# A change to a kernel

A Trainium2 kernel in Tile for eight cores. Each change is traced through the code before it is run; then its result is given, and at the end why.

## The inputs

From the reference program:

~~~python
kernel_name = 'mk_audio_tower_d1_tok_audfeat768_r4_b19ad9'
~~~

The reference program's inputs, by name, type and shape, before any split over the cores:

~~~text
x: bfloat16 [32, 125, 192]
L0_tok_w: bfloat16 [192, 1]
L0_tok_b: bfloat16 [1]
L0_attn_w_qkv: bfloat16 [576, 192]
L0_attn_b_qkv: bfloat16 [576]
L0_attn_w_proj: bfloat16 [192, 192]
L0_attn_b_proj: bfloat16 [192]
L0_attn_sw_qkv: bfloat16 [576]
L0_attn_sw_proj: bfloat16 [192]
L0_attn_s_a1: bfloat16 [1]
L0_attn_s_attn: bfloat16 [1]
L0_attn_s_a2: bfloat16 [1]
L0_attn_s_a3: bfloat16 [1]
L0_ffn_scale: bfloat16 [192]
L0_ffn_gate_w: bfloat16 [16, 192]
L0_ffn_gate_b: bfloat16 [16]
L0_ffn_w1: bfloat16 [16, 192, 384]
L0_ffn_b1: bfloat16 [16, 384]
L0_ffn_w2: bfloat16 [16, 192, 192]
L0_ffn_b2: bfloat16 [16, 192]
~~~

## The kernel

This version passes the check below. Parts that the changes do not touch are left out, as marked.

~~~python
import contextlib
import ml_dtypes
import numpy as np
import concourse.bass as bass
from concourse import mybir
BF = mybir.dt.bfloat16
F16 = mybir.dt.float16
F32 = mybir.dt.float32
I8 = mybir.dt.int8
I16 = mybir.dt.int16
U16 = mybir.dt.uint16
I32 = mybir.dt.int32
ALU = mybir.AluOpType
ACT = mybir.ActivationFunctionType
AX = mybir.AxisListType
NB, N, C, KEEP = 4, 125, 192, 88
H, DH = 12, 16
E, TOPK, INTER = 16, 4, 192
G, GB = 2, 2
T = GB * KEEP
HW = 96
NT = -(-GB * H * KEEP // 128)
C0 = 0.35815147
ALPHA, LIMIT, EPS = 1.702, 7.0, 1e-5
# ... lines 25 to 30 stand in the diff
    x = ins["x"]
    V, S, P, PE = nc.vector, nc.scalar, nc.gpsimd, nc.tensor
    def const(name, arr, dt):
        np_dt = {BF: ml_dtypes.bfloat16, F32: np.float32}[dt]
        return nc.inline_tensor(np.ascontiguousarray(arr).astype(np_dt), name=name)
    negt = np.where(np.arange(N)[None, :] < np.arange(N)[:, None], -1e-30, 0.0)
    headmask = np.zeros((128, 6))
    for h in range(6):
        headmask[16 * h : 16 * h + 16, h] = 1
    linone = np.zeros((2, E * INTER))
    linone[1] = 1
    f32pack = np.zeros((128, 128 + N + 6))
    f32pack[:, :128] = np.eye(128)
    f32pack[:N, 128 : 128 + N] = negt
    f32pack[:, 128 + N :] = headmask
    d_f32 = const("c_f32", f32pack, F32)
    d_iota = const("c_iota", np.broadcast_to(np.arange(KEEP), (N, KEEP)), BF)
    d_ones = const("c_ones", np.ones((1, 4 * T)), BF)
    d_onesf = const("c_onesf", np.ones((1, 4 * T)), F32)
    d_linone = const("c_linone", linone.reshape(1, -1), BF)
# ... lines 51 to 57 stand in the diff
    ):
        head = contextlib.ExitStack()
        hp = head.enter_context(tc.sbuf_pool(name="head", bufs=1))
        marks = {}
        def after(a, b):
            info = mybir.DependencyInfo(mybir.DependencyClass.NoSync, mybir.DependencyReason.DATA)
            tc.add_manual_dep(a.ins, b.ins.name, info, reason="issue order")
        flip = [0]
        def ps(shape, dt=F32, name="ps", g=None):
            if g is None:
                flip[0] ^= 1
                g = flip[0]
            return (pp0, pp1)[g].tile(shape, dt, name=name, tag="ps")
        blk = contextlib.ExitStack()
        blk.enter_context(tc.block(schedule_with_timeline_sim=True))
        xs = hp.tile([N, NB, C], BF, name="xs")
        nc.sync.dma_start(xs[:], x.rearrange("b t c -> t b c"))
        wtok = hp.tile([N, C], BF, name="wtok")
        nc.scalar.dma_start(wtok[:], ins["L0_tok_w"].rearrange("c o -> o c").broadcast_to([N, C]))
        scal = cp.tile([128, 5], BF, name="scal")
        nc.scalar.dma_start(scal[:, 4:5], ins["L0_tok_b"][None, :].broadcast_to([128, 1]))
        cf = cp.tile([128, 128 + N + 6], F32, name="cf")
        nc.sync.dma_start(cf[:], d_f32[:])
        identf = cf[:, 0:128]
# ... lines 82 to 87 left out
        wr = hp.tile([HW, 8, C], BF, name="wr")
# ... lines 89 to 91 left out
        with nc.allow_non_contiguous_dma(reason="small parameter columns"):
# ... lines 93 to 96 left out
            P.dma_start(scal[:, 0:1], ins["L0_attn_s_a1"][None, :].broadcast_to([128, 1]))
            P.dma_start(pcol[:, 1, 0:6], pm(ins["L0_attn_b_qkv"]))
            P.dma_start(scal[:, 2:3], ins["L0_attn_s_a2"][None, :].broadcast_to([128, 1]))
# ... lines 100 to 104 left out
        Q = [cp.tile([HW, 2 * 1360], BF, name=f"Q{g}") for g in range(G)]
        VB = [cp.tile([KEEP, GB, 12 * HW], F16, name=f"VB{g}") for g in range(G)]
        ohp = hp.tile([N, NB, 3 * KEEP], BF, name="ohp")
        xlT = cp.tile([HW, 2, NB * KEEP], BF, name="xlT")
        oT = cp.tile([HW + 1, G, 2, T], BF, name="oT")
        tT = cp.tile([HW + 1, G, 2, T], BF, name="tT")
        tF = cp.tile([HW + 1, G, 2, T], F32, name="tF")
        epst = cp.tile([128, 3], F32, name="epst")
# ... lines 113 to 120 left out
        hz = cp.tile([128, 512], BF, name="hz")
        V.memset(hz[:], 0.0)
        hot = ap_.tile([128, 512], F32, name="hot", tag="y1")
        def heat(w, src, n, behind=None):
            for _ in range(n):
                i = PE.matmul(hot[:, 0 : src.shape[-1]], lhsT=w, rhs=src, start=True, stop=True)
                if behind is not None:
                    after(i, behind)
# ... lines 129 to 162 left out
        identb = cp.tile([128, 128], BF, name="identb")
        V.tensor_copy(identb[:], identf)
        identh = cp.tile([128, 128], F16, name="identh")
# ... lines 166 to 177 left out
        wt = cp.tile([HW + 1, 2, 4 * C], BF, name="wt")
        bsw = cp.tile([HW, 8], F32, name="bsw")
        def quant(k0, k1):
            ks_ = slice(k0, k1)
            for j in range(k0, k1):
                S.activation(w8[:, j, :], wr[:, j, :], ACT.Copy, scale=rsw[:, j : j + 1])
# ... lines 184 to 187 left out
            V.tensor_tensor(bsw[:, ks_], pcol[:, 1, ks_], rsw[:, ks_], ALU.mult)
            if k0:
                V.tensor_scalar(bsw[:, ks_], bsw[:, ks_], rs2[0:HW], None, ALU.mult)
            V.tensor_copy(wi[:, ks_, 0, HW], bsw[:, ks_])
            V.tensor_tensor(wi[:, ks_, 1, HW], bsw[:, ks_], wi[:, ks_, 0, HW], ALU.subtract)
            n = k1 - k0
            for z in range(2):
                pw_ = ps([HW + 1, n, HW], BF, "pw")
                for j in range(n):
                    PE.transpose(pw_[:, j, :], wi[:, k0 + j, z, :], identb[0:HW, 0:HW])
                dst = wt[:, z, k0 * HW : k1 * HW].rearrange("c (p k) -> c p k", k=n)
                src = pw_[:].rearrange("c k p -> c p k")
                if z:
                    V.tensor_copy(dst, src)
                else:
                    S.copy(dst, src)
        quant(0, 6)
        heat(hz[:, 0:128], hz[:], 16)
        s1, sa, s2, s3 = (sf[:, i : i + 1] for i in range(4))
        rs1, rsa, rs2, rs3 = (rs[:, i : i + 1] for i in range(4))
        dv = cp.tile([128, 24], F32, name="dv")
        iv = cp.tile([128, 3], I32, name="iv")
        cell = lambda i: dv[:, i : i + 1]
        def ts(*a):
            P.tensor_scalar(*a, ALU.mult, ALU.mult)
# ... lines 213 to 216 left out
        ts(cell(2), rsa, 0.96963238 / C0, 1.0)
        ts(cell(3), rsa, rsa, 1.0 / C0)
        ts(cell(20), sa, 64.0, 1.0)
        ks = cell(20)
        ts(cell(19), s1, rs2, 0.5)
        osc = cell(19)
        swq = cp.tile([HW, 4], BF, name="swq")
        with nc.allow_non_contiguous_dma(reason="small parameter columns"):
# ... lines 225 to 230 stand in the diff
            ph_ = ps([HW, 2, T], F32, "gxh")
            pl_ = ps([HW, 2, T], F32, "gxl")
            for z in range(2):
# ... lines 234 to 246 stand in the diff
            pz = ps([KEEP, 2, C], F32, "gh")
            for z in range(2):
                for i in range(GB):
                    b = g * GB + i
                    o = KEEP * (1 - i) + z
                    PE.matmul(
                        pz[:, z, :], lhsT=ohp[:, b, o : o + 2 * KEEP - z : 2], rhs=xs[:, b, :], start=i == 0, stop=i == GB - 1
                    )
            S.copy(hs[:, g], pz[:])
# ... lines 256 to 260 left out
        V.tensor_tensor(cell(10), cell(4), cell(7), ALU.add)
        V.tensor_tensor(dv[:, 11:13], dv[:, 5:7], dv[:, 8:10], ALU.subtract)
        n0_, bI, cI = cell(10), cell(11), cell(12)
        V.reciprocal(cell(13), n0_)
        ts(cell(14), cell(13), -1.0, 1.0)
        nrx0 = cell(14)
        P.tensor_scalar(cell(15), cell(13), 0.5, -0.5, ALU.mult, ALU.add)
        qoff = cell(15)
        ts(cell(16), n0_, -30.0, 1.0)
        negL = cell(16)
        ts(cell(17), bI, 0.5, 1.0)
        ts(cell(18), cell(17), cell(17), -1.0)
        P.tensor_tensor(cell(18), cell(18), cI, ALU.add)
        ts(cell(18), cell(18), ks, ks)
        cc = cell(18)
        ts(cell(17), cell(17), ks, 1.0)
        bh = cell(17)
        rsc = hp.tile([KEEP, 2, C], BF, name="rsc")
        nc.scalar.dma_start(rsc[:, 0, :], ins["L0_attn_sw_qkv"][None, 2 * C : 3 * C].broadcast_to([KEEP, C]))
        nc.scalar.dma_start(rsc[:, 1, :], ins["L0_attn_sw_proj"][None, :].broadcast_to([KEEP, C]))
        rsf = cp.tile([KEEP, 2, C], F32, name="rsf")
        ts(rsf[:, 0, :], rsc[:, 0, :], rs1[0:KEEP], 1.0)
        ts(rsf[:, 1, :], rsc[:, 1, :], rs3[0:KEEP], s2[0:KEEP])
        for c0, c1 in ((528, 672), (1200, 1360), (1888, 2032), (2560, 2624)):
            P.memset(Q[1][:, c0:c1], 0.0)
        P.memset(VB[1][:], 0.0)
        gw = cp.tile([E, 2, HW + 1], BF, name="gw")
        fs1 = cp.tile([HW + 1, 2], F32, name="fs1")
        gwT = cp.tile([HW + 1, 2, E], F32, name="gwT")
        w1t = cp.tile([HW + 1, 2, 2, E * INTER], BF, name="w1t")
        w2 = cp.tile([128, 24, C], BF, name="w2")
        b2t = cp.tile([E, C], BF, name="b2t")
        def moe_weights():
# ... lines 294 to 306 left out
            for q in range(2):
                sl = slice(8 * q, 8 * q + 8)
# ... lines 309 to 321 left out
        res = [cp.tile([KEEP, 2, C], BF, name=f"res{g}") for g in range(G)]
        fwT = [cp.tile([E, T], BF, name=f"fwT{g}") for g in range(G)]
        fwD = [nc.dram_tensor(f"fwD{g}", [E, T], BF) for g in range(G)]
        base_ = [None] * G
        warm = cp.tile([128, 1], F32, name="warm")
        D = [{} for _ in range(G)]
        def wtile(g, shape, dt, name, tag=None):
            return wpool.tile(list(shape), dt, name=f"{name}_{g}", tag=f"{tag or name}_{g}")
        def qkv(g):
            g0 = g * T
            qk = [ps([HW, 2, T], F32, "pqk", g=g) for _ in range(2)]
            for j in range(2):
                for zo in range(2):
                    c0 = j * C + zo * HW
                    mm = [(wt[:, zi, c0 : c0 + HW], xnT[:, zi, g0 : g0 + T]) for zi in range(2)]
# ... lines 337 to 340 left out
            for j in range(2):
                for zo in range(2):
# ... lines 343 to 345 left out
                    else:
                        V.tensor_scalar(q8[:, j, zo, :], qk[j][:, zo, :], scl[:, jz : jz + 1], None, ALU.mult)
            kT = wtile(g, [HW, 2, T], BF, "kT")
            P.tensor_copy(kT[:], q8[:, 1])
            src = q8[:, 0].rearrange("p z (b t) -> p z b t", t=KEEP)
            for h in (4, 5, 0, 1, 2, 3):
                o = KEEP * h
                dst = Q[g][:].rearrange("p (z w) -> p z w", w=1360)[:, :, 0:1344]
                dst = dst.rearrange("p z (b v) -> p z b v", v=672)[:, :, :, o : o + KEEP]
                if h < 4:
                    V.tensor_scalar(dst, src, hmask[0:HW, h : h + 1], None, ALU.mult)
                else:
                    P.tensor_scalar(dst, src, hmask[0:HW, h : h + 1], 1.0, ALU.mult, ALU.mult)
            D[g]["kT"] = kT
        def scores(g):
            kT = D[g]["kT"]
            t16 = wtile(g, [128, NT, KEEP], I16, "t16")
            contrib = [[] for _ in range(NT)]
            for i in range(GB):
                for zo in range(2):
                    ts0 = (1056 * i + 528 * zo) // 128
                    for k in range(5):
                        c0 = 1344 * zo + 640 * i + 128 * k
                        contrib[ts0 + k].append((Q[g][:, c0 : c0 + 128], kT[:, zo, KEEP * i : KEEP * i + KEEP]))
            for t0, n in ((0, 4), (4, 4), (8, 5), (13, 4)):
                pss = ps([128, 5, KEEP], F32, "pss", g=g)
                for k in range(n):
                    cl = contrib[t0 + k]
                    for ci, (l, r) in enumerate(cl):
                        PE.matmul(pss[:, k, :], lhsT=l, rhs=r, start=ci == 0, stop=ci == len(cl) - 1)
                S.activation(t16[:, t0 : t0 + n, :], pss[:, 0:n, :], ACT.Copy, scale=cq)
            tl = lambda name, dt=BF, shape=(128, NT, KEEP), tag=None: wtile(g, shape, dt, name, tag)
            d = D[g]
            d["t16"] = t16
            d["t"] = tl("t")
            d["m1"] = tl("m1", BF, (128, NT, 44))
            d["m2"] = tl("m2", BF, (128, NT, 22))
            d["mx"] = tl("mx", BF, (128, NT))
            d["mx4"] = tl("mx4", BF, (128, NT, 4))
            d["xi"] = tl("xi")
            d["q"] = tl("q", I16)
# ... lines 387 to 392 stand in the diff
        def values(g):
            g0 = g * T
            pv = ps([KEEP, GB, C], F32, "pv", g=g)
            for i in range(GB):
                c0 = g0 + i * KEEP
                mm = [(xnT[:, zi, c0 : c0 + KEEP], wt[:, zi, 2 * C : 3 * C]) for zi in range(2)]
                mm += [(xlT[:, zi, c0 : c0 + KEEP], wt[0:HW, zi, 2 * C : 3 * C]) for zi in range(2)]
                for k, (l, r) in enumerate(mm):
                    PE.matmul(pv[:, i, :], lhsT=l, rhs=r, start=k == 0, stop=k == 3)
            v8 = wtile(g, [KEEP, GB, C], I8, "v8")
            V.tensor_tensor(v8[:], pv[:], rsf[:, None, 0, :].broadcast_to([KEEP, GB, C]), ALU.mult)
            vb = VB[g]
            for zo in range(2):
                blk = vb[:, :, zo * 576 : zo * 576 + 576]
                src = v8[:, :, zo * HW : zo * HW + HW].rearrange("p b (h d) -> p b h d", d=16)
                dst = blk[:, :, 0:560].rearrange("p b (h w) -> p b h w", w=112)[:, :, :, 0:16]
                P.tensor_copy(dst, src[:, :, 0:5, :])
# ... lines 410 to 643 stand in the diff
                ccx.remote_dma_broadcast_einops(
                    ev[g][:],
                    res[g][:].rearrange("p b c -> p (b c)"),
                    remote_sem=recv,
                    repeat="R p f -> S p R f",
                )
                ccx.wait_inc(recv, 16, acquire=[ev[g][:]])
        def store(g):
            ov = out.rearrange("(r g b) t c -> g r (b t) c", g=G, b=GB)[g].rearrange("r (q z) c -> q r (z c)", z=2)
            for r0, eng in ((0, nc.sync), (4, nc.scalar)):
# ... lines 654 to 733 stand in the diff
            for g in range(G):
                store(g)
~~~

## The check

Each version is built for the chip and then run in the instruction-level simulator with its race detector on. The run must end, and the outputs must be finite and agree with the reference within bounds. A version can fail by a data race, a semaphore race, a deadlock, NaN or inf, wrong values, a read of memory that it has not written, or a refusal by the build. The simulator fills memory that was never written with NaN and refuses most reads of bytes that still belong to an earlier tile. Tile gives a tile its slot at its first write; tiles of one tag take their slots in the order in which the code first writes them, while other ready work may be reordered; a deadlock over slots is found when the kernel is built.

## Change 1, to the kernel above

~~~diff
--- before.py
+++ after.py
@@ -25,6 +25,57 @@
 SILU_CAP = ALPHA * LIMIT / (1.0 + float(np.exp(-ALPHA * LIMIT)))
 def input_shard_spec():
     return {"x": (("core_a", "core_b", "hbm"), None, None)}
+class Plan:
+    SAME, CROSS, HOLD = 0.1, 0.2, 0.15
+    def __init__(self):
+        self.ops = []
+        self.up_last = None
+        self.first_up = 1 << 30
+        self.started = False
+    def add(self, eng, dur, deps, fn, prio, ready=0.0, after=None):
+        self.ops.append((eng, dur, list(deps), fn, prio, ready, after))
+        return len(self.ops) - 1
+    def order(self):
+        ops = self.ops
+        tail = [0.0] * len(ops)
+        for i in reversed(range(len(ops))):
+            for d in ops[i][2]:
+                tail[d] = max(tail[d], tail[i] + ops[i][1])
+        free, end, todo, out = {}, {}, set(range(len(ops))), []
+        while todo:
+            cand = []
+            for i in todo:
+                eng, dur, deps, _, prio, ready, after = ops[i]
+                if any(d not in end for d in deps) or (after and after[0] not in end):
+                    continue
+                t = max(ready, free.get(eng, 0.0))
+                for d in deps:
+                    t = max(t, end[d] + (self.SAME if ops[d][0] == eng else self.CROSS))
+                if after:
+                    t = max(t, end[after[0]] + after[1])
+                cand.append((t, i))
+            t0, i0 = min(cand)
+            eng = ops[i0][0]
+            t, i = min(
+                ((t, i) for t, i in cand if ops[i][0] == eng and t <= t0 + self.HOLD),
+                key=lambda c: (ops[c[1]][4], -tail[c[1]], c[1]),
+            )
+            end[i] = free[eng] = t + ops[i][1]
+            todo.remove(i)
+            out.append((t, i))
+        out.sort(key=lambda c: (c[0], c[1]))
+        return out, end
+    def emit(self, filler, warm_from):
+        out, end = self.order()
+        pe = None
+        for t, i in out:
+            if self.ops[i][0] == "E":
+                if pe is not None and t > warm_from and not self.started:
+                    for _ in range(int((t - max(pe, warm_from) - 0.1) / 0.23)):
+                        filler()
+                pe = end[i]
+                self.started = self.started or i == self.first_up
+            self.ops[i][3]()
 def kernel(tc, ins, outs):
     nc = tc.nc
     out = outs[0]
@@ -51,7 +102,7 @@
     with (
         tc.sbuf_pool(name="const", bufs=1) as cp,
         tc.sbuf_pool(name="work", bufs=1) as wpool,
-        tc.sbuf_pool(name="moe", bufs=3) as mp,
+        tc.sbuf_pool(name="moe", bufs=6) as mp,
         tc.psum_pool(name="ps0", bufs=3) as pp0,
         tc.psum_pool(name="ps1", bufs=3) as pp1,
         tc.psum_pool(name="acc", bufs=1) as ap_,
@@ -225,6 +276,7 @@
             nc.scalar.dma_start(swq[:], col(ins["L0_attn_sw_qkv"][0 : 2 * C]))
         scl = cp.tile([HW, 4], F32, name="scl")
         ts(scl[:], swq[:], rs1[0:HW], 1.0)
+        i_gx = []
         hs = cp.tile([KEEP, G, 2, C], BF, name="hs")
         for g in range(G):
             gt = slice(g * T, g * T + T)
@@ -234,13 +286,14 @@
                 for i in range(GB):
                     b = g * GB + i
                     for dst, src in ((ph_, xh), (pl_, xl)):
-                        PE.matmul(
+                        i_ = PE.matmul(
                             dst[:, z, i * KEEP : i * KEEP + KEEP],
                             lhsT=src[:, b, z * HW : z * HW + HW],
                             rhs=ohp[:, b, KEEP : 2 * KEEP],
                             start=True,
                             stop=True,
                         )
+            i_gx.append(i_)
             S.copy(xnT[0:HW, :, gt], ph_[:])
             V.tensor_copy(xlT[:, :, gt], pl_[:])
         def gather_h(g):
@@ -387,6 +440,7 @@
             d["pb"] = tl("pb", I16)
             d["y2"] = tl("y2", F32)
             d["e"] = tl("e", F16)
+            d["zz"] = t16.bitcast(F16) if hasattr(t16, "bitcast") else t16[:].bitcast(F16)
             d["sm"] = tl("sm", F32, (128, NT))
             d["si4"] = tl("si4", F16, (128, NT, 4))
             d["lw"] = d["y2"]
@@ -410,234 +464,307 @@
                 P.tensor_copy(blk[:, :, 560:576], src[:, :, 5, :])
         v4 = lambda ap: ap.rearrange("p n (a c) -> p n a c", c=4)
         flat = lambda ap: ap.rearrange("p n m -> p (n m)")
-        def softmax(g, n0, n1):
+        def softmax(g, n0, n1, t_ready, prio):
             n = n1 - n0
             d = {k: v[:, n0:n1] for k, v in D[g].items() if k not in ("kT", "hold")}
+            h_ = D[g]["hold"]
             b4 = lambda m: m[:, :, None, :].broadcast_to([128, n, 22, 4])
             t, m1, m2, mx, mx4, xi, q, pb = (d[k] for k in ("t", "m1", "m2", "mx", "mx4", "xi", "q", "pb"))
-            V.tensor_scalar(t, d["t16"], -128.0, 127.0, ALU.max, ALU.min)
-            V.tensor_tensor(m1, t[:, :, 0:44], t[:, :, 44:88], ALU.max)
-            V.tensor_tensor(m2, m1[:, :, 0:22], m1[:, :, 22:44], ALU.max)
-            V.tensor_reduce(mx, m2, AX.X, ALU.max)
-            V.tensor_copy(mx4, mx[:, :, None].broadcast_to([128, n, 4]))
-            V.tensor_tensor(v4(xi), v4(t), b4(mx4), ALU.subtract)
-            V.tensor_scalar(xi, xi, negL, None, ALU.max)
-            S.activation(q, xi, ACT.Identity, bias=qoff, scale=nrx0)
-            V.tensor_scalar(t, q, n0_, None, ALU.mult)
-            V.tensor_tensor(t, xi, t, ALU.add)
-            P.tensor_scalar(pb, q, -128.0, 16256.0, ALU.mult, ALU.add)
-            S.activation(d["y2"], t, ACT.Square, bias=bh, scale=ks)
             e, m3, m4 = d["e"], m1.bitcast(F16), m2.bitcast(F16)
-            V.scalar_tensor_tensor(flat(e), flat(d["y2"]), cc, flat(pb.bitcast(BF)), ALU.add, ALU.mult)
-            V.tensor_tensor(m3, e[:, :, 0:44], e[:, :, 44:88], ALU.add)
-            V.tensor_tensor(m4, m3[:, :, 0:22], m3[:, :, 22:44], ALU.add)
-            V.tensor_reduce(d["sm"], m4, AX.X, ALU.add)
-            V.reciprocal(d["sm"], d["sm"])
-            V.tensor_scalar(d["si4"], d["sm"][:, :, None].broadcast_to([128, n, 4]), 2.0**14, None, ALU.mult)
-            w = xi.bitcast(F16)
-            V.tensor_tensor(v4(w), v4(e), b4(d["si4"]), ALU.mult)
-            S.activation(d["lw"], w, ACT.Ln, scale=2.0**-14, bias=epst[:, 1:2])
-            ra = q.bitcast(U16)
-            marks[f"exp{g}"] = ra
-            S.activation(ra, d["lw"], ACT.Exp, scale=-1.0)
-            y = t.bitcast(F16)
-            V.tensor_scalar(y, ra, 4.0 / 3.0, None, ALU.mult)
-            V.tensor_scalar(pb.bitcast(U16), y.bitcast(U16), 0x7C00, 0x7C00, ALU.bitwise_and, ALU.bitwise_xor)
-            if "PT" not in D[g]["hold"]:
-                D[g]["hold"]["PT"] = wtile(g, [KEEP, NT * 128], F16, "PT")
-            PT = D[g]["hold"]["PT"]
+            w, ra, y = xi.bitcast(F16), q.bitcast(U16), t.bitcast(F16)
+            f = n / 8
+            if "PT" not in h_:
+                h_["PT"] = wtile(g, [KEEP, NT * 128], F16, "PT")
+            PT = h_["PT"]
+            def chain(dep, *steps, ready=0.0):
+                for eng, dur, fn in steps:
+                    dep = plan.add(eng, dur, [dep] if dep is not None else [], fn, prio, ready)
+                return dep
+            c = chain(
+                None,
+                ("V", 0.25 * f, lambda: V.tensor_scalar(t, d["t16"], -128.0, 127.0, ALU.max, ALU.min)),
+                ("V", 0.25 * f, lambda: V.tensor_tensor(m1, t[:, :, 0:44], t[:, :, 44:88], ALU.max)),
+                ("V", 0.16 * f, lambda: V.tensor_tensor(m2, m1[:, :, 0:22], m1[:, :, 22:44], ALU.max)),
+                ("V", 0.25 * f, lambda: V.tensor_reduce(mx, m2, AX.X, ALU.max)),
+                ("V", 0.1, lambda: V.tensor_copy(mx4, mx[:, :, None].broadcast_to([128, n, 4]))),
+                ("V", 0.43 * f, lambda: V.tensor_tensor(v4(xi), v4(t), b4(mx4), ALU.subtract)),
+                ("V", 0.31 * f, lambda: V.tensor_scalar(xi, xi, negL, None, ALU.max)),
+                ("A", 0.87 * f, lambda: S.activation(q, xi, ACT.Identity, bias=qoff, scale=nrx0)),
+                ready=t_ready,
+            )
+            c2 = chain(
+                c,
+                ("P", 0.81 * f, lambda: P.tensor_scalar(t, q, n0_, 1.0, ALU.mult, ALU.mult)),
+                ("V", 0.44 * f, lambda: V.tensor_tensor(t, xi, t, ALU.add)),
+                ("A", 0.87 * f, lambda: S.activation(d["y2"], t, ACT.Square, bias=bh, scale=ks)),
+                ("P", 0.81 * f, lambda: P.tensor_scalar(d["zz"], d["y2"], 1.0, cc, ALU.mult, ALU.add)),
+            )
+            c3 = plan.add("P", 0.74 * f, [c], lambda: P.tensor_scalar(pb, q, -128.0, 16256.0, ALU.mult, ALU.add), prio + 0.5)
+            c = plan.add("V", 0.44 * f, [c2, c3], lambda: V.tensor_tensor(e, d["zz"], pb.bitcast(BF), ALU.mult), prio)
+            c = chain(
+                c,
+                ("V", 0.25 * f, lambda: V.tensor_tensor(m3, e[:, :, 0:44], e[:, :, 44:88], ALU.add)),
+                ("V", 0.16 * f, lambda: V.tensor_tensor(m4, m3[:, :, 0:22], m3[:, :, 22:44], ALU.add)),
+                ("V", 0.25 * f, lambda: V.tensor_reduce(d["sm"], m4, AX.X, ALU.add)),
+                ("V", 0.12, lambda: V.reciprocal(d["sm"], d["sm"])),
+                ("V", 0.1, lambda: V.tensor_scalar(d["si4"], d["sm"][:, :, None].broadcast_to([128, n, 4]), 2.0**14, None, ALU.mult)),
+                ("V", 0.44 * f, lambda: V.tensor_tensor(v4(w), v4(e), b4(d["si4"]), ALU.mult)),
+                ("A", 0.76 * f, lambda: S.activation(d["lw"], w, ACT.Ln, scale=2.0**-14, bias=epst[:, 1:2])),
+                ("A", 0.67 * f, lambda: S.activation(ra, d["lw"], ACT.Exp, scale=-1.0)),
+            )
+            cx = c
+            c = chain(
+                c,
+                ("V", 0.25 * f, lambda: V.tensor_scalar(y, ra, 4.0 / 3.0, None, ALU.mult)),
+                ("V", 0.25 * f, lambda: V.tensor_scalar(pb.bitcast(U16), y.bitcast(U16), 0x7C00, 0x7C00, ALU.bitwise_and, ALU.bitwise_xor)),
+            )
+            outs_ = []
             for t0 in range(0, n, 8):
                 m = min(8, n - t0)
-                pt = ps([KEEP, 8, 128], F16, "pt", g=g)
-                for k in range(m):
-                    i_pt = PE.transpose(pt[:, k, :], pb[:, t0 + k, :].bitcast(F16), identh[:])
-                dst = PT[:, (n0 + t0) * 128 : (n0 + t0 + m) * 128].rearrange("p (n c) -> p n c", c=128)
+                hold = {}
+                def tr(t0=t0, m=m, hold=hold):
+                    pt = hold["pt"] = ps([KEEP, 8, 128], F16, "pt", g=g)
+                    for k in range(m):
+                        PE.transpose(pt[:, k, :], pb[:, t0 + k, :].bitcast(F16), identh[:])
+                def cp_(t0=t0, m=m, hold=hold):
+                    dst = PT[:, (n0 + t0) * 128 : (n0 + t0 + m) * 128].rearrange("p (n c) -> p n c", c=128)
+                    (S.copy if n0 == 0 else V.tensor_copy)(dst, hold["pt"][:, 0:m, :])
+                i = plan.add("E", 0.06 * m, [c], tr, prio)
                 if n0 == 0:
-                    S.copy(dst, pt[:, 0:m, :])
+                    outs_.append(plan.add("A", 0.9, [i], cp_, prio))
                 else:
-                    V.tensor_copy(dst, pt[:, 0:m, :])
-            D[g]["hold"]["i_pt"] = i_pt
-        def mix(g):
+                    outs_.append(plan.add("V", 0.6 if m == 8 else 0.13, [i], cp_, prio))
+            h_.setdefault("ptdone", []).extend(outs_)
+            h_.setdefault("expdone", []).append(cx)
+        def mix(g, prio):
             h_ = D[g]["hold"]
             PT, vb = h_["PT"], VB[g]
-            po = ps([HW, 2, T], F32, "po", g=g)
-            for i in range(GB):
-                for h in range(12):
-                    r0 = i * 1056 + h * 88
-                    i_po = PE.matmul(
-                        po[:, h // 6, KEEP * i : KEEP * i + KEEP],
-                        lhsT=vb[:, i, h * HW : h * HW + HW],
-                        rhs=PT[:, r0 : r0 + 88],
-                        start=h % 6 == 0,
-                        stop=h % 6 == 5,
-                    )
             o8 = wtile(g, [HW, 2, T], I8, "o8")
-            S.activation(o8[:], po[:], ACT.Copy, scale=osc[0:HW])
-            V.tensor_copy(oT[0:HW, g], o8[:])
-            pj = ps([KEEP, 2, C], F32, "pj", g=g)
-            for z in range(2):
-                for zi in range(2):
-                    i_pj = PE.matmul(
-                        pj[:, z, :], lhsT=oT[:, g, zi, z::2], rhs=wt[:, zi, 3 * C : 4 * C], start=zi == 0, stop=zi == 1
-                    )
-            h_["i_po"], h_["i_pj"] = i_po, i_pj
             a8 = wtile(g, [KEEP, 2, C], I8, "a8")
-            V.tensor_tensor(a8[:], pj[:], rsf[:, None, 1, :].broadcast_to([KEEP, 2, C]), ALU.mult)
             h1 = wtile(g, [KEEP, 2, C], F32, "h1")
-            V.scalar_tensor_tensor(h1[:], a8[:], s3[0:KEEP], hs[:, g], ALU.mult, ALU.add)
             st2 = wtile(g, [KEEP, 2, 6], F32, "st2")
             mv2 = wtile(g, [KEEP, 2, 2], F32, "mv2")
-            for i in range(2):
-                V.bn_stats(st2[:, i, :], h1[:, i, :])
-                V.bn_aggr(mv2[:, i, :], st2[:, i, :])
             h_["h1"], h_["mv2"] = h1, mv2
             h_["sm2"] = wtile(g, [KEEP, 4, 2], F32, "sm2")
             h_["tn"] = wtile(g, [KEEP, 2, C], F32, "tn")
-        def rstd_act(g):
+            def av():
+                po = h_["po"] = ps([HW, 2, T], F32, "po", g=g)
+                for i in range(GB):
+                    for h in range(12):
+                        r0 = i * 1056 + h * 88
+                        PE.matmul(
+                            po[:, h // 6, KEEP * i : KEEP * i + KEEP],
+                            lhsT=vb[:, i, h * HW : h * HW + HW],
+                            rhs=PT[:, r0 : r0 + 88],
+                            start=h % 6 == 0,
+                            stop=h % 6 == 5,
+                        )
+            def proj():
+                pj = h_["pj"] = ps([KEEP, 2, C], F32, "pj", g=g)
+                for z in range(2):
+                    for zi in range(2):
+                        PE.matmul(
+                            pj[:, z, :], lhsT=oT[:, g, zi, z::2], rhs=wt[:, zi, 3 * C : 4 * C], start=zi == 0, stop=zi == 1
+                        )
+            A = lambda eng, dur, deps, fn: plan.add(eng, dur, deps, fn, prio)
+            i = A("E", 1.17, h_["ptdone"], av)
+            i = A("A", 0.44, [i], lambda: S.activation(o8[:], h_["po"][:], ACT.Copy, scale=osc[0:HW]))
+            i = A("V", 0.25, [i], lambda: V.tensor_copy(oT[0:HW, g], o8[:]))
+            i = A("E", 0.38, [i], proj)
+            i = A("V", 0.47, [i], lambda: V.tensor_tensor(a8[:], h_["pj"][:], rsf[:, None, 1, :].broadcast_to([KEEP, 2, C]), ALU.mult))
+            i = A("V", 0.53, [i], lambda: V.scalar_tensor_tensor(h1[:], a8[:], s3[0:KEEP], hs[:, g], ALU.mult, ALU.add))
+            j = []
+            for k in range(2):
+                b_ = A("V", 0.27, [i], lambda k=k: V.bn_stats(st2[:, k, :], h1[:, k, :]))
+                j.append(A("V", 0.08, [b_], lambda k=k: V.bn_aggr(mv2[:, k, :], st2[:, k, :])))
+            h_["stat"] = j
+        def rstd_act(g, prio):
             h_ = D[g]["hold"]
             tsc, r1, _, _ = (h_["sm2"][:, k, :] for k in range(4))
             var = h_["mv2"][:, :, 1]
-            S.activation(tsc, var, ACT.Ln, scale=1.0 + EPS, bias=epst[0:KEEP, 2:3])
-            S.activation(tsc, tsc, ACT.Exp, scale=-0.5)
-            S.activation(r1, var, ACT.Ln, bias=epst[0:KEEP, 0:1])
-            S.activation(r1, r1, ACT.Exp, scale=-0.5)
-            return r1
-        def rstd_newton(g):
+            i = plan.add("A", 0.19, h_["stat"], lambda: S.activation(tsc, var, ACT.Ln, scale=1.0 + EPS, bias=epst[0:KEEP, 2:3]), prio)
+            i = plan.add("A", 0.12, [i], lambda: S.activation(tsc, tsc, ACT.Exp, scale=-0.5), prio)
+            j = plan.add("A", 0.19, h_["stat"], lambda: S.activation(r1, var, ACT.Ln, bias=epst[0:KEEP, 0:1]), prio + 0.2)
+            j = plan.add("A", 0.12, [j], lambda: S.activation(r1, r1, ACT.Exp, scale=-0.5), prio + 0.2)
+            h_["tsc"], h_["r1"] = i, j
+        def rstd_newton(g, prio):
             h_ = D[g]["hold"]
             var = h_["mv2"][:, :, 1]
             vv = wtile(g, [KEEP, 2, 2], F32, "vv")
             ri = wtile(g, [KEEP, 2, 2], I32, "ri")
             nw = wtile(g, [KEEP, 2, 2], F32, "nw")
             rr = h_["sm2"][:, 0:2, :]
-            V.tensor_scalar(vv[:, 0, :], var, 1.0 + EPS, EPS * EPS, ALU.mult, ALU.add)
-            V.tensor_scalar(vv[:, 1, :], var, EPS, None, ALU.add)
-            V.tensor_scalar(ri[:], vv[:].bitcast(I32), 1, None, ALU.logical_shift_right)
-            V.tensor_scalar(rr.bitcast(I32), ri[:], -1.0, float(0x5F3759DF), ALU.mult, ALU.add)
+            A = lambda deps, fn: plan.add("V", 0.07, deps, fn, prio)
+            i0 = A(h_["stat"], lambda: V.tensor_scalar(vv[:, 0, :], var, 1.0 + EPS, EPS * EPS, ALU.mult, ALU.add))
+            i = A(h_["stat"], lambda: V.tensor_scalar(vv[:, 1, :], var, EPS, None, ALU.add))
+            i = A([i0, i], lambda: V.tensor_scalar(ri[:], vv[:].bitcast(I32), 1, None, ALU.logical_shift_right))
+            i = A([i], lambda: V.tensor_scalar(rr.bitcast(I32), ri[:], -1.0, float(0x5F3759DF), ALU.mult, ALU.add))
             for _ in range(3):
-                V.scalar_tensor_tensor(nw[:], rr, -0.5, rr, ALU.mult, ALU.mult)
-                yield
-                V.tensor_tensor(nw[:], nw[:], vv[:], ALU.mult)
-                yield
-                V.scalar_tensor_tensor(rr, nw[:], 1.5, rr, ALU.add, ALU.mult)
-                yield
-        def norm(g):
+                i = A([i], lambda: V.scalar_tensor_tensor(nw[:], rr, -0.5, rr, ALU.mult, ALU.mult))
+                i = A([i], lambda: V.tensor_tensor(nw[:], nw[:], vv[:], ALU.mult))
+                i = A([i], lambda: V.scalar_tensor_tensor(rr, nw[:], 1.5, rr, ALU.add, ALU.mult))
+            h_["tsc"] = h_["r1"] = i
+        def norm(g, prio, table=()):
             h_ = D[g]["hold"]
-            tsc, r1, o1, mr = (h_["sm2"][:, k, :] for k in range(4))
+            tsc = h_["sm2"][:, 0, :]
             tn, h1, mv2 = h_["tn"], h_["h1"], h_["mv2"]
-            for i in range(2):
-                V.tensor_scalar(tn[:, i, :], h1[:, i, :], mv2[:, i, 0:1], tsc[:, i : i + 1], ALU.subtract, ALU.mult)
-            ptr = ps([HW, 2, T], F32, "ptr", g=g)
-            for i in range(2):
-                for z in range(2):
-                    PE.transpose(ptr[:, z, KEEP * i : KEEP * i + KEEP], tn[:, i, z * HW : z * HW + HW], identf[0:KEEP, 0:KEEP])
-            V.tensor_copy(tF[0:HW, g], ptr[:])
-            for z in range(2):
-                S.activation(tT[0:HW, g, z, :], ptr[:, z, :], ACT.Copy, scale=fs1[0:HW, z : z + 1])
-        def base(g):
+            n_ = [
+                plan.add(
+                    "V",
+                    0.29,
+                    [h_["tsc"]],
+                    lambda i=i: V.tensor_scalar(tn[:, i, :], h1[:, i, :], mv2[:, i, 0:1], tsc[:, i : i + 1], ALU.subtract, ALU.mult),
+                    prio,
+                )
+                for i in range(2)
+            ]
+            def tr():
+                ptr = h_["ptr"] = ps([HW, 2, T], F32, "ptr", g=g)
+                for i in range(2):
+                    for z in range(2):
+                        PE.transpose(ptr[:, z, KEEP * i : KEEP * i + KEEP], tn[:, i, z * HW : z * HW + HW], identf[0:KEEP, 0:KEEP])
+            i = plan.add("E", 0.44, n_, tr, prio)
+            h_["tT"] = []
+            h_["tT"].append(
+                plan.add("V", 0.31, [i], lambda: V.tensor_scalar(tT[0:HW, g, 0, :], h_["ptr"][:, 0, :], fs1[0:HW, 0:1], None, ALU.mult), prio)
+            )
+            h_["tT"].append(
+                plan.add(
+                    "A", 0.29, [i, *table], lambda: S.activation(tT[0:HW, g, 1, :], h_["ptr"][:, 1, :], ACT.Copy, scale=fs1[0:HW, 1:2]), prio
+                )
+            )
+            h_["tF"] = plan.add("V", 0.43, [i], lambda: V.tensor_copy(tF[0:HW, g], h_["ptr"][:]), prio + 0.1)
+        def base(g, prio):
             h_ = D[g]["hold"]
             _, r1, o1, mr = (h_["sm2"][:, k, :] for k in range(4))
-            V.tensor_scalar(o1, r1, 1.0, None, ALU.add)
-            V.tensor_tensor(mr, h_["mv2"][:, :, 0], r1, ALU.mult)
-            bs = wtile(g, [KEEP, 2, C], F32, "base")
-            for i in range(2):
-                V.tensor_scalar(bs[:, i, :], h_["h1"][:, i, :], o1[:, i : i + 1], mr[:, i : i + 1], ALU.mult, ALU.subtract)
-            base_[g] = bs
-        def logits(g):
-            pg = ap_.tile([KEEP, 2, E], F32, name="pg", tag="y0")
-            for i in range(2):
-                for z in range(2):
-                    PE.matmul(
-                        pg[:, i, :], lhsT=tF[:, g, z, KEEP * i : KEEP * i + KEEP], rhs=gwT[:, z, :], start=z == 0, stop=z == 1
-                    )
-            D[g]["hold"]["pg"] = pg
-        def gating(g):
-            pg = D[g]["hold"]["pg"]
+            bs = base_[g] = wtile(g, [KEEP, 2, C], F32, "base")
+            i = plan.add("P", 0.15, [h_["r1"]], lambda: P.tensor_scalar(o1, r1, 1.0, 1.0, ALU.add, ALU.mult), prio)
+            j = plan.add("P", 0.15, [h_["r1"]], lambda: P.tensor_tensor(mr, h_["mv2"][:, :, 0], r1, ALU.mult), prio)
+            h_["base"] = [
+                plan.add(
+                    "P",
+                    0.5,
+                    [i, j],
+                    lambda i=i: P.tensor_scalar(
+                        bs[:, i, :], h_["h1"][:, i, :], o1[:, i : i + 1], mr[:, i : i + 1], ALU.mult, ALU.subtract
+                    ),
+                    prio,
+                )
+                for i in range(2)
+            ]
+        def gating(g, prio):
+            h_ = D[g]["hold"]
+            def logits():
+                pg = h_["pg"] = ap_.tile([KEEP, 2, E], F32, name="pg", tag="y0")
+                for i in range(2):
+                    for z in range(2):
+                        PE.matmul(
+                            pg[:, i, :], lhsT=tF[:, g, z, KEEP * i : KEEP * i + KEEP], rhs=gwT[:, z, :], start=z == 0, stop=z == 1
+                        )
             w_ = lambda name, shape=(KEEP, 2, E), dt=F32: wtile(g, shape, dt, name)
             gsb, m8, ge, gm, th, gs_, fw = (
                 w_("gsb"), w_("m8", (KEEP, 2, 8)), w_("ge"), w_("gm"), w_("th"), w_("gs_", (KEEP, 2)), w_("fw", dt=BF)
             )
             bc = lambda ap: ap.broadcast_to([KEEP, 2, E])
-            V.tensor_copy(gsb[:], pg[:])
-            yield
-            V.max(m8[:, 0, :], gsb[:, 0, :])
-            V.max(m8[:, 1, :], gsb[:, 1, :])
-            yield
-            V.tensor_tensor(ge[:], gsb[:], bc(m8[:, :, 0:1]), ALU.subtract)
-            V.tensor_tensor(gm[:], gsb[:], bc(m8[:, :, 3:4]), ALU.is_ge)
-            S.activation(th[:], ge[:], ACT.Tanh, scale=0.5)
-            yield
-            V.tensor_scalar(ge[:], th[:], -1.0, 1.0, ALU.mult, ALU.add)
-            V.scalar_tensor_tensor(gm[:], th[:], 1.0, gm[:], ALU.add, ALU.mult)
-            yield
-            V.reciprocal(ge[:], ge[:])
-            yield
-            V.tensor_tensor(ge[:], ge[:], gm[:], ALU.mult)
-            yield
-            V.tensor_reduce(gs_[:], ge[:], AX.X, ALU.add)
-            yield
-            V.reciprocal(gs_[:], gs_[:])
-            yield
-            V.tensor_tensor(fw[:], ge[:], bc(gs_[:, :, None]), ALU.mult)
-            yield
-            D[g]["hold"]["fw"] = fw
-        def route(g):
-            fw = D[g]["hold"]["fw"]
-            pfw = ap_.tile([E, 2, KEEP], BF, name="pfw", tag="y0")
-            for i in range(2):
-                PE.transpose(pfw[:, i, :], fw[:, i, :], identb[0:KEEP, 0:KEEP])
-            V.tensor_copy(fwT[g][:], pfw[:].rearrange("p b t -> p (b t)"))
-            nc.sync.dma_start(fwD[g][:], fwT[g][:])
-            W3 = Wt[g][:].rearrange("p (m r) t -> p m r t", r=3)
-            fd = fwD[g][:].rearrange("(m o) t -> o m t", o=2)
-            for m0, m1 in ((0, 4), (4, 8)):
-                n = m1 - m0
-                for o in range(2):
-                    src = fd[o, None, m0:m1, :]
-                    nc.sync.dma_start(W3[:, m0:m1, 2 * o, :], src.broadcast_to([128, n, T]))
-                    nc.sync.dma_start(W3[64 * o : 64 * o + 64, m0:m1, 1, :], src.broadcast_to([64, n, T]))
-        sl_ = {}
-        def up(g, jj):
-            s = mp.tile([128, 4, T], BF, name="s")
-            l = mp.tile([128, 4, T], BF, name="l")
+            A = lambda eng, dur, deps, fn: plan.add(eng, dur, deps, fn, prio)
+            i = A("E", 0.65, [h_["tF"]], logits)
+            i = A("V", 0.1, [i], lambda: V.tensor_copy(gsb[:], h_["pg"][:]))
+            h_["pg_free"] = i
+            m_ = [A("V", 0.08, [i], lambda k=k: V.max(m8[:, k, :], gsb[:, k, :])) for k in range(2)]
+            i = A("V", 0.1, m_, lambda: V.tensor_tensor(ge[:], gsb[:], bc(m8[:, :, 0:1]), ALU.subtract))
+            j = A("V", 0.1, m_, lambda: V.tensor_tensor(gm[:], gsb[:], bc(m8[:, :, 3:4]), ALU.is_ge))
+            i = A("A", 0.12, [i, *h_.get("table", [])], lambda: S.activation(th[:], ge[:], ACT.Tanh, scale=0.5))
+            k = A("V", 0.1, [i], lambda: V.tensor_scalar(ge[:], th[:], -1.0, 1.0, ALU.mult, ALU.add))
+            j = A("V", 0.1, [i, j], lambda: V.scalar_tensor_tensor(gm[:], th[:], 1.0, gm[:], ALU.add, ALU.mult))
+            k = A("V", 0.27, [k], lambda: V.reciprocal(ge[:], ge[:]))
+            k = A("V", 0.1, [k, j], lambda: V.tensor_tensor(ge[:], ge[:], gm[:], ALU.mult))
+            j = A("V", 0.1, [k], lambda: V.tensor_reduce(gs_[:], ge[:], AX.X, ALU.add))
+            j = A("V", 0.08, [j], lambda: V.reciprocal(gs_[:], gs_[:]))
+            j = A("V", 0.1, [j, k], lambda: V.tensor_tensor(fw[:], ge[:], bc(gs_[:, :, None]), ALU.mult))
+            def flip_():
+                pfw = h_["pfw"] = ap_.tile([E, 2, KEEP], BF, name="pfw", tag="y0")
+                for i in range(2):
+                    PE.transpose(pfw[:, i, :], fw[:, i, :], identb[0:KEEP, 0:KEEP])
+            def spread():
+                V.tensor_copy(fwT[g][:], h_["pfw"][:].rearrange("p b t -> p (b t)"))
+                nc.sync.dma_start(fwD[g][:].rearrange("(o m) t -> m o t", o=2), fwT[g][:])
+                for jj in range(6):
+                    r, m0 = jj // 2, 4 * (jj % 2)
+                    dst = Wt[g][:, 4 * jj : 4 * jj + 4, :]
+                    for o in range(2):
+                        src = fwD[g][8 * o + m0 : 8 * o + m0 + 4, :][None]
+                        if r == 1:
+                            nc.sync.dma_start(dst[64 * o : 64 * o + 64], src.broadcast_to([64, 4, T]))
+                        elif r == 2 * o:
+                            nc.sync.dma_start(dst, src.broadcast_to([128, 4, T]))
+            i = A("E", 0.2, [j], flip_)
+            h_["fwT"] = A("V", 0.16, [i], spread)
+        col_ = lambda p: 3 * (p % 8) + p // 8
+        up_ev = {0: [], 1: []}
+        def up(g, jj, prio):
+            h_ = D[g]["hold"]
+            sl, lh = SL[g][:, 4 * jj : 4 * jj + 4, :], {}
+            acts = []
             for k2 in range(2):
-                pgl = ps([128, 2, T], F32, "pgl", g=g)
-                pln = ps([128, 2, T], F32, "pln", g=g)
+                for lin in range(2):
+                    hold = {}
+                    def mm(k2=k2, lin=lin, hold=hold):
+                        dst = hold["p"] = ps([128, 2, T], F32, ("pgl", "pln")[lin], g=k2)
+                        for k in range(2):
+                            j = col_(4 * jj + 2 * k2 + k)
+                            for z in range(2):
+                                PE.matmul(
+                                    dst[:, k, :],
+                                    lhsT=w1t[:, z, lin, 128 * j : 128 * j + 128],
+                                    rhs=tT[:, g, z, :],
+                                    start=z == 0,
+                                    stop=z == 1,
+                                )
+                    def ev_(k2=k2, lin=lin, hold=hold):
+                        l = lh.get("l")
+                        if l is None:
+                            l = lh["l"] = mp.tile([128, 4, T], BF, name="l")
+                        if lin:
+                            S.copy(l[:, 2 * k2 : 2 * k2 + 2, :], hold["p"][:])
+                        else:
+                            S.activation(sl[:, 2 * k2 : 2 * k2 + 2, :], hold["p"][:], ACT.Silu, scale=ALPHA)
+                    old = up_ev[k2]
+                    dep = [*h_["tT"], *old[-3:-2]]
+                    if plan.up_last is not None:
+                        dep.append(plan.up_last)
+                    i = plan.up_last = plan.add("E", 0.36, dep, mm, prio)
+                    plan.first_up = min(plan.first_up, i)
+                    i = plan.add("A", 0.34, [i], ev_, prio)
+                    old.append(i)
+                    acts.append(i)
+            i = plan.add("V", 0.25, acts, lambda: V.tensor_scalar(lh["l"][:], lh["l"][:], LIMIT + 1.0, 1.0 - LIMIT, ALU.min, ALU.max), prio)
+            j = plan.add("V", 0.25, acts, lambda: V.tensor_scalar(sl, sl, SILU_CAP, 1.0 / ALPHA, ALU.min, ALU.mult), prio)
+            h_[jj] = plan.add("V", 0.44, [i, j], lambda: V.tensor_tensor(sl, sl, lh["l"][:], ALU.mult), prio)
+        yb = {}
+        def down(g, jj, prio, w_lat, deps):
+            h_ = D[g]["hold"]
+            hh = SL[g][:, 4 * jj : 4 * jj + 4, :]
+            i = plan.add(
+                "V", 0.44, [h_[jj]], lambda: V.tensor_tensor(hh, hh, Wt[g][:, 4 * jj : 4 * jj + 4, :], ALU.mult), prio, after=(h_["fwT"], w_lat)
+            )
+            def mm():
+                if jj == 0:
+                    yb[g] = [ap_.tile([KEEP, C], F32, name=f"y{i}", tag=f"y{i}") for i in range(2)]
+                    for i in range(2):
+                        PE.matmul(yb[g][i][:], lhsT=fwT[g][:, KEEP * i : KEEP * i + KEEP], rhs=b2t[:], start=True, stop=False)
+                for k in range(4):
+                    p = 4 * jj + k
+                    for i in range(2):
+                        PE.matmul(
+                            yb[g][i][:], lhsT=SL[g][:, p, KEEP * i : KEEP * i + KEEP], rhs=w2[:, col_(p), :], start=False, stop=p == 23
+                        )
+            i = plan.add("E", 0.8, [i, *deps], mm, prio)
+            if jj == 5:
                 for k in range(2):
-                    j = 4 * jj + 2 * k2 + k
-                    for dst, lin in ((pgl, 0), (pln, 1)):
-                        for z in range(2):
-                            PE.matmul(
-                                dst[:, k, :],
-                                lhsT=w1t[:, z, lin, 128 * j : 128 * j + 128],
-                                rhs=tT[:, g, z, :],
-                                start=z == 0,
-                                stop=z == 1,
-                            )
-                S.activation(s[:, 2 * k2 : 2 * k2 + 2, :], pgl[:], ACT.Silu, scale=ALPHA)
-                S.copy(l[:, 2 * k2 : 2 * k2 + 2, :], pln[:])
-            sl_[g, jj] = s, l
-        def act(g, jj):
-            s, l = sl_[g, jj]
-            V.tensor_scalar(l[:], l[:], LIMIT + 1.0, 1.0 - LIMIT, ALU.min, ALU.max)
-            V.tensor_scalar(s[:], s[:], SILU_CAP, 1.0 / ALPHA, ALU.min, ALU.mult)
-            V.tensor_tensor(SL[g][:, 4 * jj : 4 * jj + 4, :], s[:], l[:], ALU.mult)
-        yb = {}
-        def down(g, jj):
-            if jj == 0:
-                yb[g] = [ap_.tile([KEEP, C], F32, name=f"y{i}", tag=f"y{i}") for i in range(2)]
-                for i in range(2):
-                    PE.matmul(yb[g][i][:], lhsT=fwT[g][:, KEEP * i : KEEP * i + KEEP], rhs=b2t[:], start=True, stop=False)
-            hh = SL[g][:, 4 * jj : 4 * jj + 4, :]
-            V.tensor_tensor(hh, hh, Wt[g][:, 4 * jj : 4 * jj + 4, :], ALU.mult)
-            for k in range(4):
-                j = 4 * jj + k
-                for i in range(2):
-                    PE.matmul(
-                        yb[g][i][:], lhsT=SL[g][:, j, KEEP * i : KEEP * i + KEEP], rhs=w2[:, j, :], start=False, stop=j == 23
+                    i = plan.add(
+                        "V", 0.27, [i, *h_["base"]], lambda k=k: V.tensor_tensor(res[g][:, k, :], base_[g][:, k, :], yb[g][k][:], ALU.add), prio
                     )
-            if jj == 5:
-                for i in range(2):
-                    V.tensor_tensor(res[g][:, i, :], base_[g][:, i, :], yb[g][i][:], ALU.add)
+            return i
         def exchange(g):
             with tc.collective(replica_groups=[list(range(8))], shared_outs=[ev[g][:]], sems=1) as ccx:
                 (recv,) = ccx.sems
@@ -654,80 +781,53 @@
                 eng.dma_start(ov[:, r0 : r0 + 4], ev[g][:, r0 : r0 + 4])
         for g in range(G):
             D[g]["hold"] = {}
+            heat(hz[:, 0:128], hz[:, 0:440], 3, i_gx[g])
             qkv(g)
             scores(g)
             values(g)
             gather_h(g)
-        SUBS = ((0, 8), (8, NT))
-        softmax(0, *SUBS[0])
-        softmax(0, *SUBS[1])
-        e0 = flat(D[0]["e"][:])
-        e1 = flat(D[1]["e"][:])
-        heat(identh[:], e0[:, 0:440], 14)
         moe_weights()
-        mix(0)
-        softmax(1, *SUBS[0])
-        softmax(1, *SUBS[1])
-        heat(identh[:], e1[:, 0:440], 4)
-        mix(1)
         head.close()
-        r1_0 = rstd_act(0)
-        S.activation(warm[0:KEEP], marks["exp1"][0:KEEP, 0, 0:1], ACT.Silu, bias=r1_0[:, 0:1])
         with tc.sbuf_pool(name="late", bufs=1, reuse_waits="tile") as lp:
             Wt = [lp.tile([128, 24, T], BF, name=f"Wt{g}") for g in range(G)]
             SL = [lp.tile([128, 24, T], BF, name=f"SL{g}") for g in range(G)]
             ev = [lp.tile([KEEP, 8, 2 * C], BF, name=f"ev{g}") for g in range(G)]
-            with tc.manual_schedule(engines={mybir.EngineType.PE, mybir.EngineType.DVE, mybir.EngineType.Activation}):
-                norm(0)
-                logits(0)
-                up(0, 0)
-                for _ in gating(0):
-                    pass
-                up(0, 1)
-                route(0)
-                act(0, 0)
-                nt = rstd_newton(1)
-                next(nt)
-                base(0)
-                up(0, 2)
-                next(nt)
-                next(nt)
-                act(0, 1)
-                for _ in nt:
-                    pass
-                up(0, 3)
-                norm(1)
-                logits(1)
-                act(0, 2)
-                up(0, 4)
-                act(0, 3)
-                up(0, 5)
-                for _ in gating(1):
-                    pass
-                act(0, 4)
-                up(1, 0)
-                route(1)
-                act(0, 5)
-                base(1)
-                up(1, 1)
-                act(1, 0)
-                up(1, 2)
-                act(1, 1)
-                down(0, 0)
-                up(1, 3)
-                act(1, 2)
-                down(0, 1)
-                down(0, 2)
-                up(1, 4)
-                act(1, 3)
-                down(0, 3)
-                down(0, 4)
-                up(1, 5)
-                act(1, 4)
-                down(0, 5)
-                act(1, 5)
+            plan = Plan()
+            softmax(0, 0, 8, 27.4, 0)
+            softmax(0, 8, NT, 28.3, 0.2)
+            mix(0, 0.3)
+            rstd_act(0, 0.3)
+            softmax(1, 0, 8, 30.2, 1)
+            softmax(1, 8, NT, 31.0, 1.2)
+            h0, h1_ = D[0]["hold"], D[1]["hold"]
+            table = plan.add(
+                "A",
+                1.4,
+                [h0["r1"], h0["tsc"], *h1_["expdone"]],
+                lambda: S.activation(warm[0:KEEP], epst[0:KEEP, 0:1], ACT.Silu),
+                0.5,
+            )
+            h0["table"] = h1_["table"] = [table]
+            norm(0, 0.6, [table])
+            gating(0, 2)
+            mix(1, 1.5)
+            rstd_newton(1, 1.6)
+            norm(1, 1.7, [table])
+            gating(1, 1.8)
+            base(0, 5)
+            base(1, 5)
+            for g in range(G):
                 for jj in range(6):
-                    down(1, jj)
+                    up(g, jj, 3 + g)
+            last = [h1_["fwT"], h0["fwT"], h1_["pg_free"]]
+            for g in range(G):
+                for jj in range(6):
+                    last = [down(g, jj, 6 + g, (3.7, 4.2, 4.9, 5.6, 6.2, 6.7)[jj], last)]
+            e0 = flat(D[0]["e"][:])
+            with tc.manual_schedule(
+                engines={mybir.EngineType.PE, mybir.EngineType.DVE, mybir.EngineType.Activation, mybir.EngineType.Pool}
+            ):
+                plan.emit(lambda: heat(identh[:], e0[:, 0:440], 1), 38.0)
             blk.close()
             for g in range(G):
                 exchange(g)
~~~

### Trace

1. The hunks in order.
 - `class Plan` is new: a host-side list scheduler. `order()` picks an order from times, `prio` and `tail`, and `emit()` calls the closures in that order.
 - Pool `moe` goes from `bufs=3` to `bufs=6`, and tag `s` disappears.
 - `i_gx` collects the last gather matmul of each group.
 - `d["zz"]` is an F16 view of `t16`.
 - `softmax`, `mix`, `rstd_*`, `norm`, `base`, `gating`, `up` and `down` now add closures. Several ops move to Pool. `act` and `route` are folded in.
 - `fwD` rows, SL and Wt are permuted, and w1t and w2 use `col_(p)`.
 - PSUM tiles for `up` alternate pools by `k2`.
 - The main sequence becomes plan calls plus one `manual_schedule` that includes Pool.

2. Space in `moe`. A tile [128, 4, 176] BF is 4·176·2 = 1408 B per partition. Before, two tags times 3 gave 8448 B. Now one tag `l` times 6 gives 8448 B. No growth.

3. Is `zz` safe over `t16`? The only reader of `t16` is the first op, `V.tensor_scalar(t, d["t16"], ...)`. The `zz` write follows through c and c2 on the same slice n0:n1. Slices 0:8 and 8:17 are disjoint. Both dtypes are 2 bytes wide. The writer of `zz` precedes its reader by `[c2, c3]`. Closed.

4. Values of `e`. Before, it was (y2+cc)·2^-q rounded once to F16. Now y2+cc is rounded to F16 and then scaled by the power of two in `pb.bitcast(BF)`. For normal numbers, rounding and power-of-two scaling commute, so the result is the same; only subnormals can differ, and those are tiny. `P.tensor_scalar(d["zz"], d["y2"], 1.0, cc, ...)` touches SBUF only, so the Trainium skill's rule against GpSimd in PSUM (PSUM page) is not met.

5. Routing permutation. `col_(p) = 3 * (p % 8) + p // 8`. Trip p=0 gives column 0, p=9 gives 3·1+1 = 4, p=23 gives 3·7+2 = 23. A column 3m+r holds rows 384m+128r onward: r=0 is expert 2m, r=1 is 64 rows each of 2m and 2m+1, r=2 is expert 2m+1.
 The store to `"(o m) t -> m o t"` puts expert 2m+o in row 8o+m. For jj=0, r=0 and m0=0: o=0 reads rows 0:4, experts 0, 2, 4, 6. For jj=3, r=1 and m0=4: rows 4:8 go to the lower 64 partitions and rows 12:16 to the upper. For jj=5, r=2: o=1 reads rows 12:16. All agree with columns 3m+r. `w1t` and `w2` use the same `col_`.

6. That store has destination shape [8, 2, T] and source shape [16, T]. The element order agrees: m, o, t against 2m+o, t. Whether the builder takes unequal shapes with equal counts is not shown. This stays a build risk.

7. PSUM tag `y1`: could filler `heat` write `hot` after `yb` takes the slot? `emit` calls filler only while `not self.started`, which becomes true at `first_up`. `down` needs `h_[jj]`, which follows the ups. Closed. Tag `y0` runs pg, pfw, then y0. `last` starts with both `fwT` events and `pg_free`, so the y tiles come last.

8. PSUM slots for `up`. Each call adds two tiles per pool, and `old[-3:-2]` makes a matmul follow the evacuation three tiles earlier in its own pool, matching `bufs=3`. Other tiles (ptr, po, pt) share tag `ps`; their readers are planned right behind them, but no printed dependence ties them to that count. A cycle is possible but does not show.

9. Closures: do late-bound names hold? `mm` and `ev_` bind k2, lin and hold by default arguments. `tr` and `cp_` do the same. In `norm` the comprehension uses `[h_["tsc"]]`, and its loop variable only reaches `lambda i=i`. In `gating`, `m_` uses `[i]` with loop variable k, so outer i is meant and taken.

10. `base` is different. It sets
 `i = plan.add("P", 0.15, [h_["r1"]], lambda: P.tensor_scalar(o1, r1, ...))` and `j = plan.add(... mr ...)`, then builds `h_["base"]` by a comprehension with `[i, j]` and `for i in range(2)`. Inside a comprehension `i` is the loop variable, so the deps are [0, j] and [1, j]. Ops 0 and 1 are the first two V steps of `softmax(0, 0, 8, ...)`, finished long before. Nothing depends on the `o1` op.

11. Does the order still happen to put `o1` first? Its index is lower, but the key is `(prio, -tail, index)`. `tail[o1]` is 0.0, since no op lists it. `mr` has a positive tail through the base ops, which have at least 0.27 from the `res` adds. All have prio 5.
 When r1 is done, o1 and mr have equal t; mr wins by tail. Let mr end at E. Then o1 is a candidate at E, and the base ops at E+0.1 (`SAME = 0.1`). `HOLD = 0.15` admits them: E+0.1 ≤ E+0.15. The smaller `-tail` wins, so base k=0 or 1 is chosen before o1. Next, free[P] has moved 0.5 on; o1 and the other base op have equal t, and the base op wins again. If a lower-prio Pool op comes between, o1 and the base ops then start no more than 0.1 apart and the same key decides. So both base ops are chosen ahead of o1, for g=0 and for g=1.

12. Does emission follow that? `out.sort` sorts by t, and Pool times only increase, so `self.ops[i][3]()` emits mr, base, base, o1. Tile derives RAW edges from code order, so the base ops get no edge from o1, and `manual_schedule` lists Pool, keeping the traced order.

13. Who wrote `o1` before? `o1` is `sm2[:, 2, :]`. `rstd_act` writes indices 0 and 1, `rstd_newton` writes `sm2[:, 0:2, :]`, and mr is index 3. The tile has its own tag `sm2_g` in `work` with `bufs=1`, allocated once. So `P.tensor_scalar(bs[:, i, :], h1..., o1[:, i : i + 1], mr..., ALU.mult, ALU.subtract)` reads per-partition scalars that no instruction has written. The fill value is NaN.

14. Other moved Pool ops: `mr` reads `mv2[:, :, 0]`, written under `stat`, on which r1 depends. `P.tensor_scalar(t, q, n0_, ...)` follows the ScalarE write of q in its chain. `pb` depends on c. These close.

15. Weighing. The shadowed `i` in `base` gives a read of never-written `sm2[:, 2, :]`, fixed by the plan's deterministic order, on both groups. The DMA shape and a PSUM slot cycle are only possible, and would be met earlier if real. The forecast is a failure by the unwritten read; the alternative name for the same fault is NaN.

Verdict before the run: it reads memory that it has not written, or goes out of bounds (chance of passing: 5 in 100).

### Result

The version read memory that it had not written, or went out of bounds.

~~~text
concourse.bass_interp.WorkerFailure: Worker process crashed during simulation: 1 (exit code 1), 2 (exit code 1), 3 (exit code 1), 4 (exit code 1), 5 (exit code 1), 6 (exit code 1), 7 (exit code 1), 8 (exit code 1)
Worker 1 raised RuntimeError: Attempt to read data for sbuf tensor sm2_0_596 (id: 108) accessed memory that's uninitialized
(The other workers' errors are in this exception's `raised`, and on stderr.)
~~~

## Trying a fix

Steps 10 to 13 found it: `sm2_0_596` is group 0's `sm2`, whose index 2 is `o1`, read by `base` before its write is emitted. The repair must name the `o1` op outside the comprehension's `i`, so both base ops depend on it, in both groups.

~~~diff
--- before.py
+++ after.py
@@ -639,5 +639,5 @@
             _, r1, o1, mr = (h_["sm2"][:, k, :] for k in range(4))
             bs = base_[g] = wtile(g, [KEEP, 2, C], F32, "base")
-            i = plan.add("P", 0.15, [h_["r1"]], lambda: P.tensor_scalar(o1, r1, 1.0, 1.0, ALU.add, ALU.mult), prio)
+            inc = plan.add("P", 0.15, [h_["r1"]], lambda: P.tensor_scalar(o1, r1, 1.0, 1.0, ALU.add, ALU.mult), prio)
             j = plan.add("P", 0.15, [h_["r1"]], lambda: P.tensor_tensor(mr, h_["mv2"][:, :, 0], r1, ALU.mult), prio)
             h_["base"] = [
@@ -645,5 +645,5 @@
                     "P",
                     0.5,
-                    [i, j],
+                    [inc, j],
                     lambda i=i: P.tensor_scalar(
                         bs[:, i, :], h_["h1"][:, i, :], o1[:, i : i + 1], mr[:, i : i + 1], ALU.mult, ALU.subtract
~~~

Both base ops now become candidates only after `o1` and `mr` end, so the writes are emitted first and Tile draws the edges. No tile or byte is added. The run reached simulation, so the build took the permuted store. The planned order shifts slightly, which could alter PSUM slot waits; a race or wrong values hidden behind the crash also remain possible, but the traced permutation and closures agree. A pass is likely. Chance of passing: 85 in 100.

The patched version passed the check.

The run confirms that the o1 dependence was the fault and that the check finds no second one behind it; the patched version was not run on a chip. The patch cures it: `[inc, j]` adds the one missing dependence, which the arithmetic needs, and gives up no part of the change. The feared slot waits did not stop the build.

## Why change 1 failed

A comprehension's loop variable hides an outer name in its element expression (Python's scoping), and Tile takes dependences from the order of emission (language rule). A plan entry with a missing dependence can thus put a reader ahead of its writer, and Tile then draws no edge from the write to the read. Before the change, straight code in `base` issued the `o1` write first.

A chip would be harmed too (not run): the code alone makes the scale a leftover SBUF value, which spoils `base_` and the output.

The trace in hindsight. The forecast was right. Step 10 decided it by reading `[i, j]` inside the comprehension, and step 11 showed that the order really goes wrong. Step 13 tied this to a column that nothing had written. Step 6 left open the store between `[8, 2, T]` and `[16, T]`, and step 8 a possible slot cycle on tag `ps`. The failing version had already reached the simulator, so the build had accepted the store and found no slot cycle there; the patched version keeps the store and passes, with no slot cycle in its own order.

To carry over. When straight code is turned into ops with explicit dependence lists, check each name in a list inside a comprehension against its loop variable, then run the ordering by hand to see whether the lost dependence lets the reader be emitted before its writer.
